# A change to a kernel

A Trainium2 kernel in raw Bass. Each change is traced through the code before it is run; then its result is given, and at the end why.

## The inputs

From the reference program:

~~~python
kernel_name = 'mk_macaron_d1_jaxref_r8_966a44'
_drawn_inputs = setup_inputs
def setup_inputs(seed: int=0):
    np.random.seed(seed)
    _w = jnp.asarray
    def _L0_attn_setup():
        import jax, jax.numpy as jnp
        import numpy as np
        HIDDEN = 256
        KEY_DIM = 256
        NUM_HEADS = 16
        EPS = 1e-05
        def rms_norm(x, w, eps=EPS):
            ms = jnp.mean(x * x, axis=-1, keepdims=True)
            return x * jax.lax.rsqrt(ms + eps) * w
        key = jax.random.key(seed)
        ks = jax.random.split(key, 6)
        bound = 1.0 / np.sqrt(HIDDEN)
        x = jax.random.normal(ks[0], (2, 256, HIDDEN), dtype=jnp.float32)
        rms_w = jnp.ones((HIDDEN,), dtype=jnp.float32)
        Wq = jax.random.uniform(ks[1], (HIDDEN, KEY_DIM), jnp.float32, -bound, bound)
        Wk = jax.random.uniform(ks[2], (HIDDEN, KEY_DIM), jnp.float32, -bound, bound)
        Wv = jax.random.uniform(ks[3], (HIDDEN, KEY_DIM), jnp.float32, -bound, bound)
        Wo = jax.random.uniform(ks[4], (KEY_DIM, HIDDEN), jnp.float32, -bound, bound)
        return {'x': x, 'rms_w': rms_w, 'Wq': Wq, 'Wk': Wk, 'Wv': Wv, 'Wo': Wo}
    _L0_attn_in = _L0_attn_setup()
    def _L0_ffn_setup():
        import jax, jax.numpy as jnp
        import numpy as np
        B, S, D, FF, E = (4, 256, 256, 1024, 2)
        key = jax.random.key(seed)
        k0, k1, k2, k3, k4 = jax.random.split(key, 5)
        s = 0.02
        return {'hidden_states': jax.random.normal(k0, (B, S, D), jnp.float32), 'gate_w': jax.random.normal(k1, (E, D), jnp.float32) * s, 'w_gate': jax.random.normal(k2, (E, FF, D), jnp.float32) * s, 'w_up': jax.random.normal(k3, (E, FF, D), jnp.float32) * s, 'w_down': jax.random.normal(k4, (E, D, FF), jnp.float32) * s}
    _L0_ffn_in = _L0_ffn_setup()
    _d = {'L0_attn_x': _L0_attn_in['x'], 'L0_attn_rms_w': _L0_attn_in['rms_w'], 'L0_attn_Wq': _L0_attn_in['Wq'], 'L0_attn_Wk': _L0_attn_in['Wk'], 'L0_attn_Wv': _L0_attn_in['Wv'], 'L0_attn_Wo': _L0_attn_in['Wo'], 'L0_ffn_gate_w': _L0_ffn_in['gate_w'], 'L0_ffn_w_gate': _L0_ffn_in['w_gate'], 'L0_ffn_w_up': _L0_ffn_in['w_up'], 'L0_ffn_w_down': _L0_ffn_in['w_down']}
    _x0 = _d['L0_attn_x']
    _d['L0_attn_x'] = jax.random.normal(jax.random.fold_in(jax.random.key(seed), 1), (8, 512, 256), dtype=_x0.dtype)
    del _x0
    return _d
def setup_inputs(seed=0):
    import zlib
    import numpy as np
    out = dict(_drawn_inputs(seed))
    spreads = {'L0_attn_rms_w': (1.0, 0.6)}
    factors = {'L0_attn_Wq': 8.0,
     'L0_attn_Wk': 8.0,
     'L0_attn_Wv': 2.836,
     'L0_attn_Wo': 2.777,
     'L0_ffn_gate_w': 5.196,
     'L0_ffn_w_gate': 3.817,
     'L0_ffn_w_up': 3.774,
     'L0_ffn_w_down': 3.773}
    for name, (base, spread) in spreads.items():
        noise = np.random.default_rng([zlib.crc32(name.encode()), seed]).standard_normal(out[name].shape)
        drawn = base * np.exp(spread * noise) if base else spread * noise
        out[name] = jnp.asarray(drawn.astype(out[name].dtype))
    for name, factor in factors.items():
        out[name] = (out[name] * factor).astype(out[name].dtype)
    return out
~~~

## The kernel

This version passes the check below. Parts that the changes do not touch are left out, as marked.

~~~python
from contextlib import ExitStack
import concourse.bass as bass
from concourse import mybir
F32 = mybir.dt.float32
F32R = mybir.dt.float32r
BF16 = mybir.dt.bfloat16
F16 = mybir.dt.float16
I32 = mybir.dt.int32
ALU = mybir.AluOpType
ACT = mybir.ActivationFunctionType
AX = mybir.AxisListType
P = 128
B, S, D = 8, 512, 256
E, FF = 2, 1024
H = 16
HD = D // H
T = S // P
KB = D // P
FB = FF // P
EPS = 1e-5
HUGE = 3e38
QPART = [0, 1, 0, 1]
KPART = [0, 0, 1, 1]
ROWS = HD * len(QPART)
MAX_ROWS = 2
MAX_AT_ROW = ROWS + 1
VW = 2 * HD + 1
HALVES = 2
HH = H // HALVES
GROUPS = 4
HG = H // GROUPS
PAIRS = HG // 2
ATTN_EXP = 5
MAX_SCALE = 2.0**15
TWO_SCALES = 2.0**113 * (1 + 0x7800 / 2**23)
WQ, WK, WV, WO = 0, D, 2 * D, 3 * D
QF = FB // 2
WE = 2 * 2 * KB * FF
DE = 2 * FB * D
XSCALE = 2.0**11
XW = D + 16
H_SCALE = 2.0**-54
PASSES = [[("first", 0)], [("first", 1)], [("first", 2), ("first", 3)], [("first", 4), ("first", 5)], [("second", 0)],
          [("second", 1)], [("first", 6)], [("first", 7), ("second", 2)], [("second", 3), ("second", 4)],
          [("second", 5)], [("second", 6)], [("second", 7)]]
ITEMS = [(n, i, what, b) for n, batches in enumerate(PASSES) for i, (what, b) in enumerate(batches)]
ITEM_OF = {(what, b): k for k, (n, i, what, b) in enumerate(ITEMS)}
SLOTS = [T * len(batches) + 1 for batches in PASSES]
ITEM_AT, SLOT_AT = [0], [0]
for batches, slots in zip(PASSES, SLOTS):
    ITEM_AT.append(ITEM_AT[-1] + len(batches))
    SLOT_AT.append(SLOT_AT[-1] + slots)
UNITS = [(n, s, q) for n, slots in enumerate(SLOTS) for s in range(slots) for q in range(2)]
MAX_SLOTS = max(SLOTS)
PLACES = MAX_SLOTS * P
MAX_COUNT = 2**10
XBUFS = 6
ROUTES = 4
ONES_UNIT = 8
SPARE = [u for u, (n, s, q) in enumerate(UNITS) if q == 1 and n in (0, 1, len(PASSES) - 1)]
LAST_EARLY = max(u for u in SPARE if UNITS[u][0] < 2)
FIRST_LATE = min(u for u in SPARE if UNITS[u][0] >= 2)
S_FILLS = [[(0, 3, 0)], [(1, 3, 0)], [(0, 0, 0), (0, 2, 128)], [(1, 0, 0), (1, 2, 128)], [(0, 1, 0), (1, 1, 256)]]
ST_FILLS = [[(0, 0, 0)], [(1, 0, 0)], [(0, 1, 0), (0, 3, 384)], [(1, 1, 0), (1, 3, 384)], [(0, 2, 0), (1, 2, 256)]]
KINDS = len(S_FILLS)
FILLS = KINDS * PAIRS
PARTS = B * GROUPS
PROJ = [("q", 0), ("k", 0), ("v", 0), ("v", 1), ("q", 1), ("k", 1)]
NP = len(PROJ)
GU_PIECES, DOWN_PIECES = 8, 4
PIECES = GU_PIECES + DOWN_PIECES + KB
UNIT_POINTS = 6
SLOT_POINTS = 2 * UNIT_POINTS
PASS_AT = [SLOT_POINTS * at for at in SLOT_AT[:4]] + [336, 396, 462, 522, 630, 738, 798, 865]
PART_AT = 115
PART_POINTS = 21
FILL_POINTS = PART_POINTS / 10
LEAD = 33
PAIR_LAG = 9
NORM_AT = [-40, -39.5, -38.5, -36, -34, -32.4]
RESIDUAL_AT = -33
PROJ_AT = [-30.7, -28.2, -25.7, -23.2, -20.7, -18.2]
STORE_LAG = 1.0
QK_IN_AT = [-22, -16, -14, -14]
MAX_PARTS_AT = 21.5
ROW_MAX_AT = 24
SOFTMAX_AT = 31
PV_LAG = 3
ROW_MIN_LAG = 0.0
HID_LAG = 0.0
TANH_LAG = 0.0
EXP_LAG = 0.0
COEF_LAG = 1.0
GATHER_LAG = 8
UPDATE_LAG = 16
OUT_AT = [122, 123.5, 125.5, 127.5]
ROUTE_STEPS = [("l_stats", 0, 0.0), ("l_stats", 1, 0.5), ("l_rstd", 0, 1.5), ("l_norm", 0, 4.0),
               ("l_split", 0, 6.0), ("l_dlogit", 0, 6.0), ("l_low", 0, 8.5), ("l_exp", 0, 10.5), ("l_prefix", 0, 11.0),
               ("l_pos", 0, 11.2), ("l_coef", 0, 13.0), ("l_scatter", 0, 14.5), ("l_load", 0, 19.0)]
START_AT = {("l_stats", 0): -60, ("l_stats", 1): -59.9, ("l_rstd", 0): -59.8, ("l_norm", 0): -59.7,
            ("l_split", 0): -59.6, ("l_dlogit", 0): -57.5, ("l_low", 0): -56.5, ("l_exp", 0): -56.4, ("l_prefix", 0): -55.9,
            ("l_pos", 0): -55.8, ("l_coef", 0): -55.7, ("l_scatter", 0): -55, ("l_load", 0): -54}
MAX_AT = [-59, -58, -57, -56, -55, -54, -53, -52, -51.2, -51, -46.8, -46.6]
SCALE_AT = [-50.5, 3.9, 23]
SPLIT_AT = [-50, -49, -48, -47, -46, 1.2, 2.2, 4, 5, 7, 13, 15, 26, 28]
def part_at(p, point):
    return PART_AT + PART_POINTS * p + point
def master():
    plan = []
    def put(at, *stage):
        plan.append((at, len(plan), stage))
    for u, (n, s, q) in enumerate(UNITS):
        p = PASS_AT[n] + SLOT_POINTS * s + UNIT_POINTS * q
        if s == 0 and q == 1:
            put(p, "flags", n)
            put(p + COEF_LAG, "coef", n)
        for kb in range(KB):
            put(p + kb, "gate", u, kb)
            put(p + 2 + kb, "up", u, kb)
            put(p + 10 + kb, "down", u, kb)
        put(p + 1 + TANH_LAG, "tanh", u)
        put(p + 3 + HID_LAG, "hid", u)
        put(p + 5.5, "h_split", u)
        if q:
            put(p + 11.3, "y_out", u // 2)
            put(p + 12.3, "y_store", u // 2)
    for k, (n, i, what, b) in enumerate(ITEMS):
        end = PASS_AT[n] + SLOT_POINTS * SLOTS[n] + 5.2 * i
        put(end + GATHER_LAG, "y_gather", k)
        at = end + UPDATE_LAG
        if what == "first":
            at = min(at, part_at(GROUPS * b, NORM_AT[0]) - 1)
        put(at, "x_update", k)
        at = PASS_AT[n] - LEAD - PAIR_LAG * (len(PASSES[n]) - 1 - i)
        if what == "second":
            at = max(at, part_at(GROUPS * b, OUT_AT[3] + 1))
        elif b >= 2:
            put(at - 8, "x_load", b)
        for stage, part, off in ROUTE_STEPS:
            if stage == "l_load":
                if i == len(PASSES[n]) - 1:
                    put(START_AT[stage, part] if n == 0 else at + off, stage, n)
            else:
                put(START_AT[stage, part] if n == 0 else at + off, stage, k, part)
    for w, at in enumerate(MAX_AT):
        put(at, "w_max", w)
    for k, at in enumerate(SCALE_AT):
        put(at, "w_scale", k)
    for w in range(PIECES):
        put(SPLIT_AT[w], "w_split", w)
    put(UNIT_POINTS * ONES_UNIT + 5.6, "ones")
    for b in range(B):
        first = GROUPS * b
        norm = [("stats", b, 0), ("stats", b, 1), ("rstd", b), ("norm", b), ("transpose", b, "attn", 0),
                ("transpose", b, "attn", 1)]
        for where, stage in zip(NORM_AT, norm):
            put(part_at(first, where), *stage)
        put(part_at(first, RESIDUAL_AT), "residual", b)
        for m in range(NP):
            put(part_at(first, PROJ_AT[m]), "proj", b, m)
            put(part_at(first, PROJ_AT[m] + STORE_LAG), "qk_store", b, m)
        out = [("transpose", b, "o", 0), ("transpose", b, "o", 1), ("out_proj", b, 0), ("out_proj", b, 1)]
        for where, stage in zip(OUT_AT, out):
            put(part_at(first, where), *stage)
    for p in range(PARTS):
        put(part_at(p, QK_IN_AT[p % GROUPS]), "qk_in", p)
        for f in range(FILLS):
            put(part_at(p, f * FILL_POINTS), "scores", p, f)
            put(part_at(p, f * FILL_POINTS) + ROW_MIN_LAG, "row_min", p, f)
            at = part_at(p, SOFTMAX_AT + (f + 0.5) * FILL_POINTS)
            put(at, "scores_t", p, f)
            put(at + EXP_LAG, "exp", p, f)
            put(at + FILL_POINTS, "p_lo", p, f)
            put(at + PV_LAG * FILL_POINTS - 0.2, "pv", p, f)
            if f % KINDS == KINDS - 1:
                put(at + PV_LAG * FILL_POINTS + 0.8, "o_norm", p, f // KINDS)
        put(part_at(p, MAX_PARTS_AT), "max_parts", p)
        put(part_at(p, ROW_MAX_AT), "row_max", p)
    return [stage for _, _, stage in sorted(plan)]
class Links:
    def __init__(self, eng, sem):
        self.eng, self.sem, self.n = eng, sem, 0
    def __call__(self, ins):
        self.n += 1
        ins.then_inc(self.sem, 1)
        self.eng.wait_ge(self.sem, self.n)
def macaron(nc, x, rms_w, gate_w, w_gate, w_up, w_down, w_attn, out):
    with ExitStack() as ctx:
        def sb(name, shape, dt):
            return ctx.enter_context(nc.sbuf_tensor(name, shape, dt))
        def bank(name):
            return ctx.enter_context(nc.psum_tensor(name, [P, S], F32))
        def sem(name):
            return ctx.enter_context(nc.semaphore(name))
        def sems(name, n):
            return [sem(f"{name}{i}") for i in range(n)]
        w16 = sb("w16", [P, E * WE], F16)
        wd16 = sb("wd16", [P, E * DE], F16)
        wa_hi = sb("wa_hi", [P, KB, 4 * D], F32R)
        wa_lo = sb("wa_lo", [P, KB, 4 * D], F32R)
        x_buf = [sb(f"x_buf{n}", [P, T, D], F32) for n in range(XBUFS)]
        o_buf = sb("o_buf", [P, T, D], F32)
        xn_f = sb("xn_f", [P, T, D], F32)
        xs_rows = sb("xs_rows", [P, T, XW], F32)
        xs = xs_rows[:, :, 0:D].bitcast(F16).rearrange("p i (a d) -> p i a d", a=2)
        xs_coef = xs_rows[:, :, D:D + 1]
        x_t = [sb(f"x_t{n}", [P, 2 * KB * PLACES], F16) for n in range(2)]
        ys = [sb(f"ys{n}", [P, D], F32) for n in range(2)]
        yt = [sb(f"yt{n}", [P, T, D], F32) for n in range(2)]
        zeros = sb("zeros", [P, XW], F32)
        xt_hi = sb("xt_hi", [P, KB, S], F32R)
        xt_lo = sb("xt_lo", [P, KB, S], F32R)
        hid = sb("hid", [P, 2, S], F32)
        h_hi = sb("h_hi", [P, 2, S], F16)
        h_lo = sb("h_lo", [P, 2, S], BF16)
        qt = sb("qt", [P, H, S], F16)
        kt = sb("kt", [P, H, S], F16)
        v_parts = [sb(f"v_parts{n}", [P, T, H, VW], F16) for n in range(2)]
        area = sb("area", [P, 11 * S], F32)
        xn = area[:, 0:T * D].rearrange("p (i d) -> p i d", i=T)
        qk_parts = area[:, 2 * S:4 * S].bitcast(F16).rearrange("p (c r n) -> p c r n", c=2, r=2)
        p_f32 = area[:, 4 * S:7 * S].rearrange("p (r n) -> p r n", r=3)
        p_f16 = area[:, 7 * S:11 * S].bitcast(F16).rearrange("p (k r n) -> p k r n", k=2, r=4)
        p_hi, p_lo = p_f16[:, 0], p_f16[:, 1]
        ident = sb("ident", [P, P], F32)
        upper = sb("upper", [P, P], BF16)
        ones = sb("ones", [P, P], BF16)
        ident16 = sb("ident16", [P, P], BF16)
        mask_s = sb("mask_s", [P, P], BF16)
        mask_t = sb("mask_t", [P, P], BF16)
        w_diff = sb("w_diff", [P, D], F32)
        rms_col = sb("rms_col", [P, KB], F32)
        minus_half = sb("minus_half", [P, T], F32)
        junk = sb("junk", [P, D], BF16)
        bn6 = sb("bn6", [P, T, 6], F32)
        mean_var = sb("mean_var", [P, T, 2], F32)
        scales = sb("scales", [P, 2, T], F32)
        shifts = sb("shifts", [P, 2, T], F32)
        minus_mean = sb("minus_mean", [P, T], F32)
        res_scale = sb("res_scale", [P, T], F32)
        tmp_pool = sb("tmp_pool", [P, 2, T], F32)
        row_min = sb("row_min", [P, 2, HG, T, T], F32)
        max_parts = sb("max_parts", [P, MAX_ROWS, HG * T], F16)
        max_rows = sb("max_rows", [MAX_ROWS * HG * T, P], F16)
        o_sum = sb("o_sum", [P, 2, T, HD], F32)
        recip = sb("recip", [P, 2, T], F32)
        l_bn6 = sb("l_bn6", [P, T, 6], F32)
        l_mean_var = sb("l_mean_var", [P, T, 2], F32)
        l_scale = sb("l_scale", [P, T], F32)
        l_shift = sb("l_shift", [P, T], F32)
        l_tmp = sb("l_tmp", [P, T], F32)
        l_minus_mean = sb("l_minus_mean", [P, T], F32)
        dlogit = sb("dlogit", [P, T], F32)
        neg_abs = sb("neg_abs", [P, T], F32)
        e_abs = sb("e_abs", [P, T], F32)
        prob = sb("prob", [P, T], F32)
        sel0 = [sb(f"sel0{n}", [P, T + 1], BF16) for n in range(2)]
        from_top = [sb(f"from_top{n}", [P, T], F32) for n in range(2)]
        from_top_i = sb("from_top_i", [P, T], I32)
        high_place = sb("high_place", [P, T], F32)
        place = [sb(f"place{n}", [P, T], I32) for n in range(ROUTES)]
        coef_in = [sb(f"coef_in{n}", [P, MAX_SLOTS], F32) for n in range(2)]
        coef = [sb(f"coef{n}", [P, MAX_SLOTS], F32) for n in range(2)]
        low_count = [sb(f"low_count{n}", [1, 1], I32) for n in range(3)]
        w_max = sb("w_max", [P, GU_PIECES + DOWN_PIECES], F32)
        w_max1 = sb("w_max1", [P, 3], F32)
        wa_max = sb("wa_max", [P, KB], F32)
        rms_abs = sb("rms_abs", [P, KB], F32)
        w_top = sb("w_top", [1, 1], F32)
        w_exp = sb("w_exp", [1, 2], I32)
        w_two = sb("w_two", [1, 2], I32)
        w_two16 = sb("w_two16", [1, 2], BF16)
        w_scale = sb("w_scale", [P, 3, 2], F32)
        g_scale = sb("g_scale", [P, 1], F32)
        y_inv = sb("y_inv", [P, 1], F32)
        s_scale = sb("s_scale", [P, 1], F32)
        ps_g, ps_u, ps_y = bank("ps_g"), bank("ps_u"), bank("ps_y")
        ps_w = [bank(f"ps_w{n}") for n in range(3)]
        ps_v = [bank(f"ps_v{n}") for n in range(2)]
        ps_o = [v[:, 0:2 * T * VW].rearrange("p (h i c) -> p h i c", h=2, i=T) for v in ps_v]
        qk_scratch = nc.dram_tensor("qk_scratch", [2 * HALVES, 2, HH, HD, S], F16, kind="Internal").ap()
        max_scratch = nc.dram_tensor("max_scratch", [GROUPS, MAX_ROWS * HG * T, P], F16, kind="Internal").ap()
        x_sorted = [nc.dram_tensor(f"x_sorted{n}", [PLACES, XW], F32, kind="Internal").ap() for n in range(2)]
        y_sorted = [nc.dram_tensor(f"y_sorted{n}", [PLACES, D], F32, kind="Internal").ap() for n in range(2)]
        w_in = sems("w_in", PIECES)
        small_in, x_in, x_out = sem("small_in"), sems("x_in", B), sems("x_out", B)
        max_saved, max_in = sem("max_saved"), sem("max_in")
        qk_saved, qk_loaded = sems("qk_saved", HALVES), sems("qk_loaded", GROUPS)
        zeroed, scattered, xt_loaded = sems("zeroed", 2), sem("scattered"), sem("xt_loaded")
        y_saved, gathered = sems("y_saved", 2), sems("gathered", 2)
        const_ready, ones_ready, diff_ready = sem("const_ready"), sem("ones_ready"), sem("diff_ready")
        zero_ready, v_ones_ready = sem("zero_ready"), sem("v_ones_ready")
        w_sum_done, w_max_done, w_top_done, w_two_done, w_scale_done = (
            sem("w_sum_done"), sem("w_max_done"), sem("w_top_done"), sem("w_two_done"), sem("w_scale_done"))
        w_two_out = sem("w_two_out")
        w_hi_done, w_ready = sem("w_hi_done"), sem("w_ready")
        l_stats, l_rstd, l_xn, l_hi, l_lo = sem("l_stats"), sem("l_rstd"), sem("l_xn"), sem("l_hi"), sem("l_lo")
        l_dlogit, l_exp, l_prefix, l_pos = sem("l_dlogit"), sem("l_exp"), sem("l_prefix"), sem("l_pos")
        stats_done, rstd_done, res_scale_done = sem("stats_done"), sem("rstd_done"), sem("res_scale_done")
        xn_ready = sem("xn_ready")
        t_done, xt_hi_done, xt_lo_done = sem("t_done"), sem("xt_hi_done"), sem("xt_lo_done")
        g_done, u_done, tanh_done = sem("g_done"), sem("u_done"), sem("tanh_done")
        gated, h_done = sem("gated"), sem("h_done")
        h_hi_done, h_lo_done = sem("h_hi_done"), sem("h_lo_done")
        down_done, y_copied, x_updated = sem("down_done"), sem("y_copied"), sem("x_updated")
        l_coef, coef_loaded, coef_done, y_inv_done = sem("l_coef"), sems("coef_loaded", 2), sem("coef_done"), sem("y_inv_done")
        proj_done, part1_done, part2_done = sem("proj_done"), sem("part1_done"), sem("part2_done")
        min_done = sem("min_done")
        s_done, max_done, max_parts_done, mt_done, max_rows_done = (
            sem("s_done"), sem("max_done"), sem("max_parts_done"), sem("mt_done"), sem("max_rows_done"))
        st_done, exp_done, pv_done = sem("st_done"), sem("exp_done"), sem("pv_done")
        s_scale_done = sem("s_scale_done")
        lo_done, lo_pool_done = sem("lo_done"), sem("lo_pool_done")
        o_summed, o_normed, wo_done, x_c_ready = sem("o_summed"), sem("o_normed"), sem("wo_done"), sem("x_c_ready")
        dve_link, pool_link = sem("dve_link"), sem("pool_link")
        def flat(ap):
            return ap.rearrange("p a b -> p (a b)")
        def w_at(kind, part, kb, f):
            return ((kind * 2 + part) * KB + kb) * FF + f
        def wd_at(part, f):
            return (part * FB + f) * D
        raw, stage, split = [], [], []
        for e in range(E):
            for kind, w in ((0, w_gate), (1, w_up)):
                for kb in range(KB):
                    n = 2 * kind + kb
                    raw.append(w[:, e, kb, :])
                    stage.append(flat((qt, kt)[e][:, 4 * n:4 * n + 4, :].bitcast(F32)))
                    split.append([w16[:, e * WE + w_at(kind, part, kb, 0):e * WE + w_at(kind, part, kb, FF)]
                                  for part in range(2)])
        for e in range(E):
            for q in range(2):
                n = 2 * e + q
                raw.append(flat(w_down[:, e, q * QF:(q + 1) * QF, :]))
                stage.append(area[:, n * QF * D:(n + 1) * QF * D])
                split.append([wd16[:, e * DE + wd_at(part, q * QF):e * DE + wd_at(part, (q + 1) * QF)]
                              for part in range(2)])
        for kb in range(KB):
            raw.append(w_attn[:, kb, :])
            stage.append(flat(x_buf[3 + kb][:]))
            split.append([w[:, kb, :] for w in (wa_hi, wa_lo)])
        order = master()
        halves = (range(T // 2), range(T // 2, T))
        def x_of(b):
            return x_buf[b % XBUFS]
        sets = {st[1:3]: n for n, st in enumerate([st for st in order if st[0] == "transpose" and st[3] == 0])}
        bank_of, free, turns = {}, {}, [None, None, None]
        for st in order:
            if st[0] in ("transpose", "proj", "out_proj", "row_max", "l_prefix", "w_scale", "scores", "scores_t"):
                n = len(free)
                bank_of[st], free[st] = ps_w[n % 3], turns[n % 3]
                turns[n % 3] = {"transpose": lambda b, kind, kb: (xt_lo_done, 2 * sets[b, kind] + kb + 1),
                                "proj": lambda b, m: (part2_done, NP * b + m + 1),
                                "out_proj": lambda b, g: (x_c_ready, 2 * b + g + 1),
                                "row_max": lambda p: (max_rows_done, p + 1),
# ... lines 356 to 359 left out
        def lo_of(f):
            if f % KINDS == KINDS - 1:
                return lo_pool_done, f // KINDS + 1
            return lo_done, f - f // KINDS + 1
        def y_stores(n, parity):
            return 16 * ((SLOT_AT[n + 1] + 1 - parity) // 2)
        def gate_bank(u):
            return ps_v[0] if u in SPARE else ps_g
        def up_bank(u):
            return ps_v[1] if u in SPARE else ps_u
        def bank_user(u):
            same = [v for v in range(max(u - 2, 0), u) if (v in SPARE) == (u in SPARE)]
            return same[-1] if same else None
        def x_t_of(n):
            return x_t[n % 2][:, 0:2 * KB * P * SLOTS[n]].rearrange("p (c t) -> p c t", c=2 * KB)
        block = ctx.enter_context(nc.Block())
        @block.sync
        def _(sp):
            def batch_view(ap, b):
                return ap[b].rearrange("(i p) d -> p i d", p=P)
# ... lines 380 to 382 left out
            def zero(n, blocks):
                for i in blocks:
                    sp.dma_start(x_sorted[n][i * P:(i + 1) * P, :], zeros[:]).then_inc(zeroed[n], 16)
            for w in range(PIECES):
                sp.dma_start(stage[w], raw[w]).then_inc(w_in[w], 16)
                if w == GU_PIECES // 2 - 1:
                    sp.wait_ge(zero_ready, 1)
# ... lines 390 to 392 left out
            for st in order:
# ... lines 394 to 415 left out
                elif what == "x_update" and ITEMS[st[1]][2] == "second":
# ... lines 417 to 419 left out
                    sp.dma_start(batch_view(out, b), x_of(b)[:]).then_inc(x_out[b], 16)
                elif what == "qk_store" and PROJ[st[2]][0] != "v":
                    b, m = st[1:]
                    kind, g = PROJ[m]
                    c = "qk".index(kind)
                    sp.wait_ge(part2_done, NP * b + m + 1)
                    sp.dma_start(qk_scratch[2 * g + c].rearrange("r h d t -> (h d) r t"),
                                 qk_parts[:, c]).then_inc(qk_saved[g], 16)
                elif what == "qk_in":
                    p = st[1]
                    b, r = p // GROUPS, p % GROUPS
                    g = r * HALVES // GROUPS
                    sp.wait_ge(qk_saved[g], 32 * (b + 1))
                    if b == 0:
                        sp.wait_ge(ones_ready, 1)
                    else:
                        sp.wait_ge(st_done, FILLS * (p - GROUPS + 1))
                    to = slice(HG * r, HG * r + HG)
                    of = slice(HG * r - HH * g, HG * r - HH * g + HG)
# ... lines 439 to 444 left out
                elif what == "row_max":
                    p = st[1]
                    g = p % GROUPS
                    heads = slice(HG * g, HG * g + HG)
                    sp.wait_ge(max_rows_done, p + 1)
# ... lines 450 to 569 left out
        def _(act):
            for st in order:
                what, ps = st[0], bank_of.get(st)
                if what == "w_max" and st[1] >= GU_PIECES:
                    w = st[1]
                    act.wait_ge(w_in[w], 16)
                    if w > GU_PIECES:
                        act.wait_ge(w_sum_done, w - GU_PIECES)
                    act.activation(flat(hid[:]), stage[w], ACT.Abs,
                                   accum_out=w_max[:, w:w + 1]).then_inc(w_sum_done, 1)
                elif what == "w_split":
                    w = st[1]
                    act.wait_ge(w_in[w], 16)
                    of = 2 if w >= GU_PIECES + DOWN_PIECES else w // GU_PIECES
                    act.wait_ge(w_scale_done, of + 1)
                    if of < 2:
                        ins = act.activation(split[w][0], stage[w], ACT.Copy, scale=w_scale[:, of, 0:1])
                    else:
                        for inv, cols in enumerate((slice(0, WO), slice(WO, WO + D))):
                            ins = act.activation(split[w][0][:, cols], stage[w][:, cols], ACT.Copy,
                                                 scale=w_scale[:, of, inv:inv + 1])
                    ins.then_inc(w_hi_done, 1)
# ... lines 592 to 635 left out
                elif what == "y_store":
# ... lines 637 to 639 left out
                    if s == 0 and n >= 2:
                        for parity in range(min(ITEM_AT[n - 1], 2)):
                            act.wait_ge(gathered[parity], 64 * ((ITEM_AT[n - 1] + 1 - parity) // 2))
                    act.dma_start(y_sorted[n % 2][s * P:(s + 1) * P, :], ys[g % 2][:]).then_inc(y_saved[g % 2], 16)
                elif what == "norm":
                    b = st[1]
                    act.wait_ge(rstd_done, b + 1)
                    if b:
                        act.wait_ge(t_done, 2 * sets[b - 1, "attn"] + 2)
                    else:
                        act.wait_ge(w_ready, GU_PIECES + DOWN_PIECES)
                    for i in range(T):
# ... lines 652 to 654 left out
                elif what == "transpose":
# ... lines 656 to 659 left out
                    act.wait_ge(t_done, 2 * n + kb + 1)
                    scale = rms_col[:, kb:kb + 1] if kind == "attn" else 1.0
                    act.activation(xt_hi[:, kb, :], ps[:], ACT.Copy, scale=scale).then_inc(xt_hi_done, 1)
                elif what == "proj":
                    b, m = st[1:]
                    kind, g = PROJ[m]
                    act.wait_ge(proj_done, NP * b + m + 1)
                    if kind == "v":
                        if b == 0:
                            act.wait_ge(v_ones_ready, 2)
                        if b >= 2:
                            act.wait_ge(pv_done, GROUPS * FILLS * (b - 1))
                        act.activation(v_parts[b % 2][:, 2 * g:2 * g + 2, :, 0:HD],
                                       ps[:].rearrange("p (i h d) -> p i h d", i=2, h=H),
                                       ACT.Copy).then_inc(part1_done, 1)
                    else:
                        if g:
                            act.wait_ge(qk_saved[0], 32 * (b + 1))
                        elif b:
                            act.wait_ge(qk_saved[1], 32 * b)
                        act.activation(qk_parts[:, "qk".index(kind), 0, :], ps[:], ACT.Copy,
                                       scale=-1.0 if kind == "q" else 1.0).then_inc(part1_done, 1)
                elif what == "row_max":
                    p = st[1]
# ... lines 684 to 700 left out
        def _(dve):
# ... lines 702 to 705 left out
            for st in order:
                what, ps = st[0], bank_of.get(st)
                if what == "w_max" and st[1] < GU_PIECES:
                    w = st[1]
                    dve.wait_ge(w_in[w], 16)
                    ins = dve.tensor_reduce(w_max[:, w:w + 1], stage[w], AX.X, ALU.max, apply_absolute_value=True)
                    if w == GU_PIECES - 1:
                        link(ins)
                        dve.tensor_reduce(w_max1[:, 0:1], w_max[:, 0:GU_PIECES], AX.X, ALU.max).then_inc(w_max_done, 1)
                elif what == "w_scale":
# ... lines 716 to 719 left out
                    elif k == 2:
                        dve.scalar_tensor_tensor(out=rms_abs[:], in0=rms_col[:], scalar=-1.0, in1=rms_col[:],
                                                 op0=ALU.mult, op1=ALU.max)
                        for kb in range(KB):
                            w = GU_PIECES + DOWN_PIECES + kb
                            dve.wait_ge(w_in[w], 16)
                            ins = dve.tensor_reduce(wa_max[:, kb:kb + 1], stage[w][:, 0:WO], AX.X, ALU.max,
                                                    apply_absolute_value=True)
                        link(ins)
# ... lines 729 to 732 left out
                    link(dve.tensor_scalar(w_exp[:, 0:1], w_top[:].bitcast(I32), 23, None, ALU.logical_shift_right))
                    link(dve.tensor_scalar(w_exp[:, 0:1], w_exp[:, 0:1], -1, 253 + (ATTN_EXP if k == 2 else 15),
                                           ALU.mult, ALU.add))
                    link(dve.tensor_scalar(w_exp[:, 0:1], w_exp[:, 0:1], 240, None, ALU.min))
                    link(dve.tensor_scalar(w_exp[:, 1:2], w_exp[:, 0:1], -1, 254, ALU.mult, ALU.add))
                    link(dve.tensor_scalar(w_two[:], w_exp[:], 23, None, ALU.logical_shift_left))
# ... lines 739 to 741 left out
                    if k == 0:
# ... lines 743 to 746 left out
                        ins.then_inc(w_scale_done, 1)
                    else:
                        ins.then_inc(w_scale_done, 1)
                        dve.wait_ge(w_scale_done, k + 1)
                        if k == 1:
                            dve.tensor_scalar(y_inv[:], y_inv[:], w_scale[:, 1, 1:2], None, ALU.mult).then_inc(y_inv_done, 1)
                        else:
                            dve.tensor_scalar(s_scale[:], w_scale[:, 2, 1:2], w_scale[:, 2, 1:2], -1.0 / 16.0,
                                              ALU.mult, ALU.mult).then_inc(s_scale_done, 1)
                    dve.wait_ge(w_scale_done, k + 1)
                elif what == "w_split":
                    w = st[1]
                    dve.wait_ge(w_hi_done, w + 1)
                    if w < GU_PIECES + DOWN_PIECES:
                        ins = dve.scalar_tensor_tensor(out=split[w][1], in0=stage[w],
                                                       scalar=w_scale[:, w // GU_PIECES, 0:1],
                                                       in1=split[w][0], op0=ALU.mult, op1=ALU.subtract)
                    else:
                        for inv, cols in enumerate((slice(0, WO), slice(WO, WO + D))):
                            ins = dve.scalar_tensor_tensor(out=split[w][1][:, cols], in0=stage[w][:, cols],
                                                           scalar=w_scale[:, 2, inv:inv + 1],
                                                           in1=split[w][0][:, cols].bitcast(F32), op0=ALU.mult,
# ... lines 769 to 786 left out
                elif what == "l_dlogit":
# ... lines 788 to 801 left out
                    dve.scalar_tensor_tensor(out=neg_abs[:], in0=dlogit[:], scalar=-1.0, in1=dlogit[:],
                                             op0=ALU.mult, op1=ALU.min).then_inc(l_dlogit, 1)
                elif what == "l_pos":
                    n = st[1]
# ... lines 806 to 833 left out
                elif what == "stats":
                    b, part = st[1:]
                    if part == 0:
                        dve.wait_ge(x_updated, ITEM_OF["first", b] + 1)
                    for i in halves[part]:
                        ins = dve.bn_stats(bn6[:, i, :], x_of(b)[:, i, :])
                    if part:
# ... lines 841 to 843 left out
                        ins.then_inc(stats_done, 1)
                elif what == "residual":
                    b = st[1]
                    dve.wait_ge(xn_ready, b + 1)
# ... lines 848 to 852 left out
                elif what == "transpose":
                    b, kind, kb = st[1:]
                    dve.wait_ge(xt_hi_done, 2 * sets[b, kind] + kb + 1)
                    if kind == "attn":
                        ins = dve.scalar_tensor_tensor(
                            out=xt_lo[:, kb, :], in0=ps[:], scalar=rms_col[:, kb:kb + 1],
                            in1=xt_hi[:, kb, :].bitcast(F32), op0=ALU.mult, op1=ALU.subtract)
                    else:
                        ins = dve.tensor_tensor(xt_lo[:, kb, :], ps[:], xt_hi[:, kb, :].bitcast(F32),
                                                ALU.subtract)
                    ins.then_inc(xt_lo_done, 1)
                elif what == "proj":
                    b, m = st[1:]
                    kind, g = PROJ[m]
                    dve.wait_ge(part1_done, NP * b + m + 1)
                    if kind == "v":
                        ins = dve.tensor_tensor(v_parts[b % 2][:, 2 * g:2 * g + 2, :, HD:2 * HD],
                                                ps[:].rearrange("p (i h d) -> p i h d", i=2, h=H),
                                                v_parts[b % 2][:, 2 * g:2 * g + 2, :, 0:HD], ALU.subtract)
                    else:
                        c = "qk".index(kind)
                        ins = dve.scalar_tensor_tensor(out=qk_parts[:, c, 1, :], in0=ps[:],
                                                       scalar=-1.0 if kind == "q" else 1.0, in1=qk_parts[:, c, 0, :],
                                                       op0=ALU.mult, op1=ALU.subtract)
                    ins.then_inc(part2_done, 1)
                elif what == "row_min":
# ... lines 879 to 883 left out
                    if kind == KINDS - 1:
                        ins = dve.tensor_reduce(minima[:, :, 0, 1], ps[:].rearrange("p (h n) -> p h n", h=2),
                                                AX.X, ALU.min)
                    elif kind < 2:
                        ins = dve.tensor_reduce(minima[:, kind, 0, 3:4], ps[:], AX.X, ALU.min)
                    else:
                        ins = dve.tensor_reduce(minima[:, kind - 2, :, 0], ps[:].rearrange("p (j n) -> p j n", j=T),
                                                AX.X, ALU.min)
                    ins.then_inc(max_done, 1)
                    if f == FILLS - 1:
                        dve.wait_ge(max_done, FILLS * p + f)
                        dve.tensor_reduce(row_min[:, p % 2, :, 0, 2], row_min[:, p % 2, :, 1:, 0], AX.X,
                                          ALU.min).then_inc(min_done, 1)
                elif what == "max_parts":
                    p = st[1]
# ... lines 899 to 912 left out
                elif what == "o_norm":
                    p, r = st[1:]
                    b = p // GROUPS
                    pair = PAIRS * p + r
                    dve.wait_ge(pv_done, KINDS * (pair + 1))
                    if p % GROUPS == 0 and r == 0 and b:
                        dve.wait_ge(t_done, 2 * sets[b - 1, "o"] + 2)
                    dve.tensor_reduce(o_sum[:], ps_o[pair % 2][:, :, :, 0:2 * HD].rearrange("p h i (r d) -> p h i d r", r=2),
# ... lines 921 to 923 left out
                    dve.wait_ge(o_summed, pair + 1)
                    at = HD * (HG * (p % GROUPS) + 2 * r)
                    dve.tensor_tensor(o_buf[:, :, at:at + 2 * HD].rearrange("p i (h d) -> p h i d", h=2), o_sum[:],
                                      recip[:].unsqueeze(3).to_broadcast([P, 2, T, HD]),
# ... lines 928 to 934 left out
        def _(pe):
            def three(out_ap, a, b, first, last, check=True):
                n = len(a)
                for i in range(n):
                    (a_hi, a_lo), (b_hi, b_lo) = a[i], b[i]
                    for j, (l, r) in enumerate(((a_hi, b_hi), (a_hi, b_lo), (a_lo, b_hi))):
                        ins = pe.matmul(out_ap, l, r, start=first and i == 0 and j == 0,
                                        stop=last and i == n - 1 and j == 2, skip_group_check=not check)
                return ins
            count, expert = {}, {}
            def gate_up(u, kind, part, kb, f):
                n, s, _ = UNITS[u]
                at = w_at(kind, part, kb, f * P)
                if s in (0, SLOTS[n] - 1):
                    at += WE * (s > 0)
                    return w16[:, at:at + P]
                return w16[:, bass.ds(expert[n, s] + at, P)]
            def down(u, part, f):
                n, s, _ = UNITS[u]
                at = wd_at(part, f)
                if s in (0, SLOTS[n] - 1):
                    at += DE * (s > 0)
                    return wd16[:, at:at + D]
                return wd16[:, bass.ds(expert[n, s] // 2 + at, D)]
            for st in order:
# ... lines 960 to 986 left out
                elif what in ("gate", "up"):
                    u, kb = st[1:]
                    n, s, q = UNITS[u]
                    kind, ps = (0, gate_bank(u)) if what == "gate" else (1, up_bank(u))
                    if what == "gate" and kb == 0 and q == 0 and 0 < s < SLOTS[n] - 1:
                        expert[n, s] = pe.snap((P * s + MAX_COUNT - count[n]) // MAX_COUNT * WE, min_val=0, max_val=WE)
                    if kb == 0:
# ... lines 994 to 997 left out
                        if s == 0 and q == 0 and what == "gate":
                            pe.wait_ge(xt_loaded, 16 * (n + 1))
                            pe.wait_ge(l_pos, ITEM_AT[n + 1])
                        if bank_user(u) is not None:
                            pe.wait_ge(gated if what == "gate" else h_done, bank_user(u) + 1)
                        elif u == FIRST_LATE:
                            pe.wait_ge(o_summed, PAIRS * PARTS)
# ... lines 1005 to 1013 left out
                    if kb == KB - 1:
                        ins.then_inc(g_done if what == "gate" else u_done, 1)
                elif what == "down":
                    u, part = st[1:]
# ... lines 1018 to 1034 left out
                elif what == "transpose":
                    b, kind, kb = st[1:]
                    if kb == 0:
                        if kind == "o":
                            pe.wait_ge(o_normed, GROUPS * PAIRS * (b + 1))
                        else:
                            pe.wait_ge(xn_ready, b + 1)
                    src = o_buf if kind == "o" else xn
                    for i in range(T):
                        ins = pe.transpose(ps[:, i * P:(i + 1) * P], src[:, i, kb * P:(kb + 1) * P], ident[:])
                    ins.then_inc(t_done, 1)
                elif what == "proj":
                    b, m = st[1:]
                    kind, g = PROJ[m]
# ... lines 1049 to 1052 left out
                    if kind == "v":
                        for t in range(2):
                            cols = slice((2 * g + t) * P, (2 * g + t + 1) * P)
                            ins = three(ps[:, t * D:(t + 1) * D],
                                        [(xt_hi[:, kb, cols], xt_lo[:, kb, cols]) for kb in range(KB)],
                                        [(wa_hi[:, kb, WV:WV + D], wa_lo[:, kb, WV:WV + D]) for kb in range(KB)],
                                        True, True)
                    else:
                        at = (WQ if kind == "q" else WK) + g * P
                        ins = three(ps[:], [(wa_hi[:, kb, at:at + P], wa_lo[:, kb, at:at + P]) for kb in range(KB)],
                                    [(xt_hi[:, kb, :], xt_lo[:, kb, :]) for kb in range(KB)], True, True)
                    ins.then_inc(proj_done, 1)
                elif what == "scores":
                    p, f = st[1:]
                    if f == 0:
                        pe.wait_ge(qk_loaded[p % GROUPS], 128 * (p // GROUPS + 1))
                    for n, (hh, i, at) in enumerate(S_FILLS[f % KINDS]):
                        h = HG * (p % GROUPS) + 2 * (f // KINDS) + hh
                        keys = P * (i + 1)
                        pe.matmul(ps[:, at:at + keys], qt[0:MAX_AT_ROW, h, i * P:keys], kt[0:MAX_AT_ROW, h, 0:keys],
# ... lines 1073 to 1081 left out
                elif what == "scores_t":
# ... lines 1083 to 1085 left out
                    for n, (hh, j, at) in enumerate(ST_FILLS[f % KINDS]):
                        h = HG * (p % GROUPS) + 2 * (f // KINDS) + hh
                        rows = slice(0, MAX_AT_ROW + MAX_ROWS)
                        pe.matmul(ps[:, at:at + S - P * j], kt[rows, h, j * P:(j + 1) * P],
# ... lines 1090 to 1093 left out
                elif what == "pv":
                    p, f = st[1:]
                    b, n = p // GROUPS, FILLS * p + f
                    pe.wait_ge(*lo_of(n))
                    if n == 0:
                        pe.wait_ge(gated, LAST_EARLY + 1)
                        pe.wait_ge(h_done, LAST_EARLY + 1)
                    elif f % KINDS == 0 and n >= 2 * KINDS:
                        pe.wait_ge(o_summed, n // KINDS - 1)
                    if f == 0 and p % GROUPS == 0:
                        pe.wait_ge(part2_done, NP * b + 4)
                    for hh, j, at in ST_FILLS[f % KINDS]:
                        h = HG * (p % GROUPS) + 2 * (f // KINDS) + hh
                        for i in range(j, T):
                            for part in (p_hi, p_lo):
# ... lines 1109 to 1126 left out
def kernel(L0_attn_x, L0_attn_rms_w, L0_attn_Wq, L0_attn_Wk, L0_attn_Wv, L0_attn_Wo, L0_ffn_gate_w,
# ... lines 1128 to 1131 left out
    def rows(w):
        w = np.asarray(w)
        w = w.reshape(*w.shape[:-2], w.shape[-2] // P, P, w.shape[-1])
        return np.ascontiguousarray(np.moveaxis(w, -2, 0))
# ... lines 1136 to 1146 left out
    args = [nc.dram_tensor(n, a.shape, mybir.dt.from_np(a.dtype), kind="ExternalInput").ap()
            for n, a in arrays.items()]
    args.append(nc.dram_tensor("out", (B, S, D), F32, kind="ExternalOutput").ap())
# ... lines 1150 to 1153 left out
~~~

## The check

Each version is built for the chip and then run in the instruction-level simulator with its race detector on. The run must end, and the outputs must be finite and agree with the reference within bounds. A version can fail by a data race, a semaphore race, a deadlock, NaN or inf, wrong values, a read of memory that it has not written, or a refusal by the build. The simulator fills memory that was never written with NaN and refuses most reads of bytes that still belong to an earlier tile. The race detector takes semaphore waits and drains, with what follows from them, as order. Queue order serves between TensorE's matmuls and transposes, except in the row-tile case below; on another engine it does not order a compute instruction's write after an earlier compute instruction's read, whatever the distance. It also counts as data races, when nothing orders them, two engines on one PSUM bank and 32-partition quadrant, reads included; two matmuls from different row tiles of one tiling mode into one bank and quadrant; and two Pool instructions in which different Q7 cores both read or both write the same 16 partitions, the cores being counted from each operand's start partition. A wait on an engine's compute instruction covers its earlier compute instructions. Most reads of SBUF or PSUM bytes last written under another tensor's name are refused, padding included.

## Change 1, to the kernel above

~~~diff
--- before.py
+++ after.py
@@ -72,8 +72,8 @@
 UNIT_POINTS = 6
 SLOT_POINTS = 2 * UNIT_POINTS
 PASS_AT = [SLOT_POINTS * at for at in SLOT_AT[:4]] + [336, 396, 462, 522, 630, 738, 798, 865]
-PART_AT = 115
-PART_POINTS = 21
+PART_AT = 97
+PART_POINTS = 21.3
 FILL_POINTS = PART_POINTS / 10
 LEAD = 33
 PAIR_LAG = 9
@@ -82,6 +82,11 @@
 PROJ_AT = [-30.7, -28.2, -25.7, -23.2, -20.7, -18.2]
 STORE_LAG = 1.0
 QK_IN_AT = [-22, -16, -14, -14]
+NORM0_AT = [-20, -19.8, -19.4, -18.4, -17, -16]
+RESIDUAL0_AT = -13
+PROJ0_AT = [-15.2, -13.7, -12.2, -10.7, -9.2, -7.7]
+QK_IN0_AT = -12
+AT_ONCE = (0, 2)
 MAX_PARTS_AT = 21.5
 ROW_MAX_AT = 24
 SOFTMAX_AT = 31
@@ -93,7 +98,7 @@
 COEF_LAG = 1.0
 GATHER_LAG = 8
 UPDATE_LAG = 16
-OUT_AT = [122, 123.5, 125.5, 127.5]
+OUT_AT = [124.5, 126, 128, 130]
 ROUTE_STEPS = [("l_stats", 0, 0.0), ("l_stats", 1, 0.5), ("l_rstd", 0, 1.5), ("l_norm", 0, 4.0),
                ("l_split", 0, 6.0), ("l_dlogit", 0, 6.0), ("l_low", 0, 8.5), ("l_exp", 0, 10.5), ("l_prefix", 0, 11.0),
                ("l_pos", 0, 11.2), ("l_coef", 0, 13.0), ("l_scatter", 0, 14.5), ("l_load", 0, 19.0)]
@@ -129,7 +134,7 @@
         put(end + GATHER_LAG, "y_gather", k)
         at = end + UPDATE_LAG
         if what == "first":
-            at = min(at, part_at(GROUPS * b, NORM_AT[0]) - 1)
+            at = min(at, part_at(GROUPS * b, NORM_AT[0] if b not in AT_ONCE else NORM0_AT[0]) - 0.5)
         put(at, "x_update", k)
         at = PASS_AT[n] - LEAD - PAIR_LAG * (len(PASSES[n]) - 1 - i)
         if what == "second":
@@ -153,17 +158,18 @@
         first = GROUPS * b
         norm = [("stats", b, 0), ("stats", b, 1), ("rstd", b), ("norm", b), ("transpose", b, "attn", 0),
                 ("transpose", b, "attn", 1)]
-        for where, stage in zip(NORM_AT, norm):
+        for where, stage in zip(NORM_AT if b not in AT_ONCE else NORM0_AT, norm):
             put(part_at(first, where), *stage)
-        put(part_at(first, RESIDUAL_AT), "residual", b)
+        put(part_at(first, RESIDUAL_AT if b not in AT_ONCE else RESIDUAL0_AT), "residual", b)
         for m in range(NP):
-            put(part_at(first, PROJ_AT[m]), "proj", b, m)
-            put(part_at(first, PROJ_AT[m] + STORE_LAG), "qk_store", b, m)
+            at = part_at(first, (PROJ_AT if b not in AT_ONCE else PROJ0_AT)[m])
+            put(at, "proj", b, m)
+            put(at + STORE_LAG, "qk_store", b, m)
         out = [("transpose", b, "o", 0), ("transpose", b, "o", 1), ("out_proj", b, 0), ("out_proj", b, 1)]
         for where, stage in zip(OUT_AT, out):
             put(part_at(first, where), *stage)
     for p in range(PARTS):
-        put(part_at(p, QK_IN_AT[p % GROUPS]), "qk_in", p)
+        put(part_at(p, QK_IN0_AT if p in (0, 2 * GROUPS) else QK_IN_AT[p % GROUPS]), "qk_in", p)
         for f in range(FILLS):
             put(part_at(p, f * FILL_POINTS), "scores", p, f)
             put(part_at(p, f * FILL_POINTS) + ROW_MIN_LAG, "row_min", p, f)
~~~

### Trace

1. The hunks in order.
 - `PART_AT` 115→97 and `PART_POINTS` 21→21.3 (`FILL_POINTS` 2.13). Every attention stage moves in `master()`.
 - New `NORM0_AT`, `RESIDUAL0_AT`, `PROJ0_AT`, `QK_IN0_AT`, `AT_ONCE = (0, 2)`: later offsets for batches 0 and 2.
 - `OUT_AT` → 124.5, 126, 128, 130. This also moves the lower bound on the "second" routes.
 - `x_update` of a "first" item is capped 0.5 before its own batch's stats.
 - norm, residual, proj, `qk_store` and `qk_in` use the new lists.

 No buffer, shape, operand or wait is edited; only the order of the stages changes.

2. How order matters. Each engine walks `order` and takes its own stages. If every wait names a stage earlier in that list, or an earlier engine in the same stage, the waits cannot form a cycle. So check that each moved stage has its producers listed first, and each buffer reuse a chain of waits.

3. Are `x_update` and `stats` still in order? The wait is `dve.wait_ge(x_updated, ITEM_OF["first", b] + 1)`.
 - b=0: the pass ends at 60, last `y_store` 66.3, gather 68, update min(76, 76.5)=76, stats 77.
 - b=2: end 228, gather 236, update min(244, 246.9)=244, stats 247.4.
 - b=7: end 630, gather 638, update min(646, 652.9)=646, before `second 2` at 651.2.

 Updates in item order are 76, 136, 244, 249.2, 352, 357.2, 412, 472, 538, 646, 651.2 and on. The count matches the item numbers.

4. Does batch 0 collide with weight staging in `area`? `norm` for b=0 is at 78.6 and waits `w_ready` for 12 pieces. The last split is at 28. `ones` is at 53.6, and `qk_in` p=0 at 85 waits `ones_ready`. `qt` and `kt` have left their staging role by then.

5. Do `proj`, store and load chain for batch 0? Transposes are at 80 and 81, proj at 81.8, 83.3, 84.8, 86.3, 87.8, 89.3. The q0 and k0 stores are at 82.8 and 84.3; `qk_in` p=0 at 85 waits `qk_saved[0]` for 32. Scores begin at 97. Part 2 loads half 1 at 125.6, its stores being at 88.8 and 90.3. For b=2 the k0 store is at 254.7 and `qk_in` p=8 at 255.4. That load also waits `st_done` 50; part 4's last `scores_t` is at 97+85.2+51.235=233.4. Every producer is listed first.

6. Is `qk_scratch` overwritten while an older load still reads it? `qk_store` itself waits only `part2_done`, so the chain must come through PE: `scores` with f=0 waits `qk_loaded[p % GROUPS]`, and a later `proj` carries that order through `proj_done`, `part1_done`, `part2_done`. Half 1 is read by parts 2 and 3. Part 4b-1's scores start at -21.3 relative to part 4b, and proj m=4 is at -20.7. That is 161.5 against 160.9 for b=1. For b=2 it is -9.2. Half 0 has far more room: part 1's scores at 118.3, proj m=0 of b=1 at 151.5. The PE wait precedes the projection, so the store is ordered after the loads.

7. Does `qk_parts` get overwritten before its store ends? ACT waits `qk_saved[0]` at 32*(b+1) for g=1, and `qk_saved[1]` at 32*b for g=0. The b=2 store of m=1 at -12.7 comes before proj m=4 at -9.2. Ordered and acyclic.

8. `xt_hi`/`xt_lo` and `sets`. Transpose sets fall at attn0 80, attn1 148.2, o0 221.5, attn2 250.4, o1 306.7, attn3 318.6, o2 391.9, attn4 403.8. This is the same sequence as before (81, 165, 237, 249, 321, 333). The reading stages end in between: proj1 164, `out_proj` 0 at 227, proj2 259.7, `out_proj` 1 at 312.2. No two sets interleave, and `sets` keeps its numbers.

9. The residual for b=0 and 2 now follows two projections. It waits `xn_ready`, which `norm` gave at -18.4. The next batch's `stats` come later on DVE, and `rstd` and `norm` follow those. `out_proj` 0 is at 225, residual 0 at 84. Its body is left out; nothing printed needs it before the projections.

10. Output side. The last `o_norm` of a batch is at 63.9+31+20.235+7.19=122.3, before 124.5. The next batch's first `o_norm` is at about 133 and waits `t_done` for transposes at 124.5 and 126. V: proj v of b=2 at 255.2 waits `pv_done` 40, reached at 218.3. For b=3, 326.9 against 303.5.

11. Shared PSUM with the expert units. `pv` n=0 is at 135.3 and waits `gated` and `h_done` through `LAST_EARLY`, whose unit starts at 114 with `hid` at 117. `FIRST_LATE` starts at 871 and waits `o_summed` for all pairs; the last `o_norm` is at 815.7. No `ps_v` overlap and no cycle.

12. Second routes. The bound `part_at(4b, 131)` gives 228, 313.2, 398.4, 483.6, 568.8, 654, 739.2, 824.4. The pass-driven starts are 303, 363, 489, 588, 597, 705, 765, 832. Every bound is below its start, so no route moves, and the last `out_proj` at 823.4 precedes 832.

13. Could the rotation of `ps_w` make PE wait on a later stage? Users seen on the printed lines are released within their own stage. `l_prefix` is the suspect, since `l_pos` follows 0.2 later and the release lines are partly left out. Scores lie at 97+2.13k and `scores_t` 0.115 after, so two uses can fit in that window. For `first 7` the window is 491 to 491.2, with uses at 491.05 and 491.165. A third is needed to reach the same bank: proj is at 492.3, transposes at 489 and 490.6, `row_max` at 483.1. None falls inside. At 197 only one use falls inside. At 374 and 440 one each; at 608 one at most. No cycle from this.

14. Inside a part, the last `row_min` is at 19.17, `max_parts` 21.5, `row_max` 24, the first `scores_t` 32.065. `p_lo`, `pv` and `o_norm` keep their distances in fills: `exp` n+4 comes 4 fills after `exp` n, and `pv` n at 3 fills minus 0.2. A float tie between `p_lo` f and `scores_t` f+1 concerns different fills, and the printed `pv` wait through `lo_of` is unaffected.

15. Weighing. No fault was followed to a failure. The riskiest place is the reuse of `qk_scratch` with 0.6 points of margin, closed by `pe.wait_ge(qk_loaded[p % GROUPS], 128 * (p // GROUPS + 1))` standing before proj m=4 on PE. The remaining doubt lies in left-out waits that might assume the old place of a moved stage. A pass is forecast.

Verdict before the run: it passes the check (chance of passing: 86 in 100).

### Result

The version passed the check. It also gave the right result on a Trainium2 chip.

## Why change 1 passed

A near version deadlocked:

~~~text
DeadlockException: Deadlock detected!
simulate(): machine quiescent with 39 timeline(s) still parked — deadlock:
  core 0 I-1083: parked on SemWait { wait: SyncWait { sync_type: semaphore, id: 181, ant_name: Some("h_hi_done"), wait_mode: sem_ge_imm, wait_value: Some(37), wait_reg: None }, receive_overhead_ns: 35 }
  core 0 I-18865: parked on SemWait { wait: SyncWait { sync_type: semaphore, id: 207, ant_name: Some("o_normed"), wait_mode: sem_ge_imm, wait_value: Some(8), wait_reg: None }, receive_overhead_ns: 29 }
[cut]
~~~

From that version to this one:

~~~diff
--- before.py
+++ after.py
@@ -87,5 +87,5 @@
 PROJ0_AT = [-15.2, -13.7, -12.2, -10.7, -9.2, -7.7]
 QK_IN0_AT = -12
-FIRST_UPDATE_LAG = 12
+AT_ONCE = (0, 2)
 MAX_PARTS_AT = 21.5
 ROW_MAX_AT = 24
@@ -99,5 +99,5 @@
 GATHER_LAG = 8
 UPDATE_LAG = 16
-OUT_AT = [122, 123.5, 125.5, 127.5]
+OUT_AT = [124.5, 126, 128, 130]
 ROUTE_STEPS = [("l_stats", 0, 0.0), ("l_stats", 1, 0.5), ("l_rstd", 0, 1.5), ("l_norm", 0, 4.0),
                ("l_split", 0, 6.0), ("l_dlogit", 0, 6.0), ("l_low", 0, 8.5), ("l_exp", 0, 10.5), ("l_prefix", 0, 11.0),
@@ -135,5 +135,5 @@
         at = end + UPDATE_LAG
         if what == "first":
-            at = min(at, part_at(GROUPS * b, NORM_AT[0] if b else NORM0_AT[0]) - 0.5)
+            at = min(at, part_at(GROUPS * b, NORM_AT[0] if b not in AT_ONCE else NORM0_AT[0]) - 0.5)
         put(at, "x_update", k)
         at = PASS_AT[n] - LEAD - PAIR_LAG * (len(PASSES[n]) - 1 - i)
@@ -159,9 +159,9 @@
         norm = [("stats", b, 0), ("stats", b, 1), ("rstd", b), ("norm", b), ("transpose", b, "attn", 0),
                 ("transpose", b, "attn", 1)]
-        for where, stage in zip(NORM_AT if b else NORM0_AT, norm):
+        for where, stage in zip(NORM_AT if b not in AT_ONCE else NORM0_AT, norm):
             put(part_at(first, where), *stage)
-        put(part_at(first, RESIDUAL_AT if b else RESIDUAL0_AT), "residual", b)
+        put(part_at(first, RESIDUAL_AT if b not in AT_ONCE else RESIDUAL0_AT), "residual", b)
         for m in range(NP):
-            at = part_at(first, (PROJ_AT if b else PROJ0_AT)[m])
+            at = part_at(first, (PROJ_AT if b not in AT_ONCE else PROJ0_AT)[m])
             put(at, "proj", b, m)
             put(at + STORE_LAG, "qk_store", b, m)
@@ -170,5 +170,5 @@
             put(part_at(first, where), *stage)
     for p in range(PARTS):
-        put(part_at(p, QK_IN_AT[p % GROUPS] if p else QK_IN0_AT), "qk_in", p)
+        put(part_at(p, QK_IN0_AT if p in (0, 2 * GROUPS) else QK_IN_AT[p % GROUPS]), "qk_in", p)
         for f in range(FILLS):
             put(part_at(p, f * FILL_POINTS), "scores", p, f)
~~~

The version holds because each blocking stage still comes after its producers in `order`. The case that separates it from the near version is the output transpose. PE runs `pe.wait_ge(o_normed, GROUPS * PAIRS * (b + 1))`, which is 8 for batch 0. The last `o_norm` of a batch falls at 63.9 + 31 + 20.235 + 6.39 + 0.8 = 122.325. `OUT_AT = [124.5, 126, 128, 130]` lies after it.

The near version has 122 there, 0.325 too early. DVE then meets its own `transpose` branch before `o_norm`. It waits `xt_hi_done`; ACT waits `t_done`; PE waits `o_normed` 8, which only the DVE stage behind can raise. The message shows that wait parked. `h_hi_done` 37 is likely fallout: unit 36's `h_split` is at 221.5, after the blocked transpose at 219, so an engine parked there does not reach it.

With `PART_POINTS = 21` the last `o_norm` was at 63 + 31 + 19.95 + 6.3 + 0.8 = 121.05, so 122 was safe in the passing kernel.

The rule is from the code: every engine walks one list, so a stage must follow what its wait needs wherever the engine that raises it is itself held in that stage. The remaining differences between the two versions, chiefly for batch 2, are not needed to explain this cycle; no run separates them.

The trace in hindsight. Step 10 decided it: "122.3, before 124.5" is the margin whose loss deadlocked the near version, and it recounts as 122.325. The step gives the two positions but does not draw the PE, ACT and DVE cycle that a reversed order would make; step 2 supplies the general rule. Step 15 names the `qk_scratch` reuse as riskiest; its 0.6-point margin is real (161.5 against 160.9), but the `OUT_AT` margin is the one a run has shown to matter.



Steps 9 and 13 rested partly on left-out lines (the residual body, the release list); the pass settles that those waits fit this order in the simulator.

To carry over. When a schedule constant such as `PART_POINTS` stretches one set of stages while another set keeps fixed offsets, recompute the last producer against the first consumer, and check every engine that takes the consumer stage before it reaches the producer.
